# A change to a kernel

A Trainium2 kernel in Tile for eight cores. Each change is traced through the code before it is run; then its result is given, and at the end why.

## The inputs

From the reference program:

~~~python
kernel_name = 'mk_prb_d1_jaxref_r4_0970cb'
_drawn_inputs = setup_float32
def setup_float32(seed: int=0):
    np.random.seed(seed)
    _w = jnp.asarray
    def _L0_attn_setup():
        import jax, jax.numpy as jnp
        import numpy as np
        B, L, D = (2, 512, 256)
        H, HD = (16, 64)
        LD = 64
        key = jax.random.key(0)
        ks = jax.random.split(key, 6)
        s = lambda fan_in: 1.0 / np.sqrt(fan_in)
        x_bld = jax.random.normal(ks[0], (B, L, D), dtype=jnp.float32)
        Wq = jax.random.normal(ks[1], (D, H, HD), dtype=jnp.float32) * s(D)
        Wkv_down = jax.random.normal(ks[2], (D, LD), dtype=jnp.float32) * s(D)
        Wk_up = jax.random.normal(ks[3], (LD, H, HD), dtype=jnp.float32) * s(LD)
        Wv_up = jax.random.normal(ks[4], (LD, H, HD), dtype=jnp.float32) * s(LD)
        Wout = jax.random.normal(ks[5], (H, HD, D), dtype=jnp.float32) * s(H * HD)
        return {'x_bld': x_bld, 'Wq': Wq, 'Wkv_down': Wkv_down, 'Wk_up': Wk_up, 'Wv_up': Wv_up, 'Wout': Wout}
    _L0_attn_in = _L0_attn_setup()
    def _L0_ffn_setup():
        import jax, jax.numpy as jnp
        import numpy as np
        D_MODEL = 256
        key = jax.random.key(0)
        k_x, k_w, k_a1, k_a2 = jax.random.split(key, 4)
        x = jax.random.normal(k_x, (4, 512, D_MODEL), dtype=jnp.float32)
        weight = jax.random.normal(k_w, (D_MODEL, D_MODEL), dtype=jnp.float32) * 0.02
        aux_weight1 = jax.random.normal(k_a1, (D_MODEL, D_MODEL), dtype=jnp.float32) * 0.02
        aux_weight2 = jax.random.normal(k_a2, (D_MODEL, D_MODEL), dtype=jnp.float32) * 0.02
        bias = jnp.zeros((D_MODEL,), dtype=jnp.float32)
        return {'x': x, 'weight': weight, 'aux_weight1': aux_weight1, 'aux_weight2': aux_weight2, 'bias': bias}
    _L0_ffn_in = _L0_ffn_setup()
    _d = {'L0_attn_x_bld': _L0_attn_in['x_bld'], 'L0_attn_Wq': _L0_attn_in['Wq'], 'L0_attn_Wkv_down': _L0_attn_in['Wkv_down'], 'L0_attn_Wk_up': _L0_attn_in['Wk_up'], 'L0_attn_Wv_up': _L0_attn_in['Wv_up'], 'L0_attn_Wout': _L0_attn_in['Wout'], 'L0_ffn_weight': _L0_ffn_in['weight'], 'L0_ffn_aux_weight1': _L0_ffn_in['aux_weight1'], 'L0_ffn_aux_weight2': _L0_ffn_in['aux_weight2'], 'L0_ffn_bias': _L0_ffn_in['bias']}
    _x0 = _d['L0_attn_x_bld']
    _d['L0_attn_x_bld'] = jax.random.normal(jax.random.fold_in(jax.random.key(0), 1), (8, 1024, 256), dtype=_x0.dtype)
    del _x0
    return _d
def setup_float32(seed=0):
    import zlib
    import numpy as np
    out = dict(_drawn_inputs(seed))
    spreads = {'L0_ffn_bias': (0.0, 0.1)}
    factors = {}
    for name, (base, spread) in spreads.items():
        noise = np.random.default_rng([zlib.crc32(name.encode()), seed]).standard_normal(out[name].shape)
        drawn = base * np.exp(spread * noise) if base else spread * noise
        out[name] = jnp.asarray(drawn.astype(out[name].dtype))
    for name, factor in factors.items():
        out[name] = (out[name] * factor).astype(out[name].dtype)
    return out
def setup_inputs():
    return {k: jnp.asarray(v).astype(jnp.bfloat16) for k, v in setup_float32(0).items()}
~~~

## The kernel

This version passes the check below.

~~~python
import concourse.tile as tile
from concourse import bass, mybir
from concourse.libnrt import PhysicalAddress
from concourse.replica_groups import get_dma_mask_from_physical, logical_to_physical_core_id
BF = mybir.dt.bfloat16
F32 = mybir.dt.float32
ACT = mybir.ActivationFunctionType
ALU = mybir.AluOpType
ET = mybir.EngineType
NC = 4
ORDER = (3, 2, 1, 0)
LAST = ORDER[-1]
def input_shard_spec():
    return {"L0_attn_x_bld": (("core_a", "core_b", "hbm"), None, None)}
def kernel(tc, ins, outs):
    nc = tc.nc
    x = ins["L0_attn_x_bld"]
    out = outs[0]
    with (
        tc.sbuf_pool(name="const", bufs=1) as cp,
        tc.sbuf_pool(name="work", bufs=2) as wp,
        tc.sbuf_pool(name="pp", bufs=8) as pp,
        tc.psum_pool(name="ps", bufs=1) as sps,
        tc.psum_pool(name="po", bufs=1) as ops,
        tc.psum_pool(name="pm", bufs=1) as mps,
    ):
        msgs = [[2 * c, 2 * c + 1] for c in ORDER[:-1]] + [[2 * LAST], [2 * LAST + 1]]
        recv = [cp.tile([128, 8, len(m), 256], BF, name=f"recv{i}") for i, m in enumerate(msgs)]
        with tc.collective(replica_groups=[list(range(8))], shared_outs=[r[:] for r in recv], sems=NC + 1) as cc:
            with tc.manual_schedule(engines={ET.PE, ET.Activation, ET.DVE, ET.Pool}):
                body(tc, nc, cc, ins, x, out, recv, cp, wp, pp, sps, ops, mps)
def body(tc, nc, cc, ins, x, out, recv, cp, wp, pp, sps, ops, mps):
    warm = cp.tile([128, 512], BF, name="warm")
    nc.vector.memset(warm[:], 0.0)
    x_sb = cp.tile([128, 8, 256], BF, name="x_sb")
    xr = x[0].rearrange("(t p) d -> p t d", p=128)
    kw_sb = cp.tile([64, 1024], BF, name="kw_sb")
    wv_sb = cp.tile([64, 1024], BF, name="wv_sb")
    wq_sb = cp.tile([128, 2, 1024], BF, name="wq_sb")
    wqr = ins["L0_attn_Wq"].rearrange("(c p) h k -> p c (h k)", p=128)
    wd_sb = cp.tile([128, 2, 2, 64], BF, name="wd_sb")
    wdr = ins["L0_attn_Wkv_down"].rearrange("(c p) l -> p c l", p=128)
    wo_sb = cp.tile([128, 8, 256], BF, name="wo_sb")
    w1_sb = cp.tile([128, 2, 256], BF, name="w1_sb")
    w2_sb = cp.tile([128, 2, 256], BF, name="w2_sb")
    w3_sb = cp.tile([128, 2, 256], BF, name="w3_sb")
    bias_sb = cp.tile([128, 256], BF, name="bias_sb")
    ident = cp.tile([128, 128], BF, name="ident")
    def ld_x(i, eng):
        eng.dma_start(out=x_sb[:, 2 * i:2 * i + 2, :], in_=xr[:, 2 * i:2 * i + 2, :])
    ld_x(3, nc.sync)
    nc.scalar.dma_start(out=kw_sb[:], in_=ins["L0_attn_Wk_up"].rearrange("c h k -> c (h k)"))
    ld_x(0, nc.sync)
    nc.scalar.dma_start(out=wq_sb[:, :, 0:512], in_=wqr[:, :, 0:512])
    ld_x(1, nc.sync)
    nc.scalar.dma_start(out=wd_sb[:, :, 0, :], in_=wdr)
    ld_x(2, nc.sync)
    nc.sync.dma_start(out=wq_sb[:, :, 512:1024], in_=wqr[:, :, 512:1024])
    nc.sync.dma_start(out=wv_sb[:], in_=ins["L0_attn_Wv_up"].rearrange("c h k -> c (h k)"))
    nc.sync.dma_start(out=wo_sb[:], in_=ins["L0_attn_Wout"].rearrange("(j s) k o -> (s k) j o", s=2))
    nc.sync.dma_start(out=w1_sb[:], in_=ins["L0_ffn_weight"].rearrange("(c p) o -> p c o", p=128))
    nc.sync.dma_start(out=w2_sb[:], in_=ins["L0_ffn_aux_weight1"].rearrange("(c p) o -> p c o", p=128))
    nc.sync.dma_start(out=w3_sb[:], in_=ins["L0_ffn_aux_weight2"].rearrange("(c p) o -> p c o", p=128))
    nc.sync.dma_start(out=bias_sb[:], in_=ins["L0_ffn_bias"][None, :].to_broadcast([128, 256]))
    nhalf = cp.tile([128, 2], F32, name="nhalf")
    nc.gpsimd.memset(nhalf[:], -0.5)
    nc.gpsimd.memset(ident[:], 1.0)
    nc.gpsimd.affine_select(out=ident[:], in_=ident[:], pattern=[[-1, 128]], compare_op=ALU.is_equal,
                            fill=0.0, base=0, channel_multiplier=1)
    wkbd = cp.tile([128, 8, 128], BF, name="wkbd")
    wvbd = cp.tile([128, 8, 128], BF, name="wvbd")
    nc.vector.memset(wkbd[:], 0.0)
    nc.vector.memset(wvbd[:], 0.0)
    lat_aug = cp.tile([128, 8, 65], BF, name="lat_aug")
    nc.vector.memset(lat_aug[:, :, 64:65], 1.0)
    flip = [0]
    def stage(shape, dt):
        flip[0] += 1
        n = ("m", "s0", "o", "s1", "s2")[flip[0] % 5]
        return {"m": mps, "o": ops}.get(n, sps).tile(shape, dt, name=n)
    def stage2(shape, dt):
        flip[0] += 1
        return (mps, sps)[flip[0] % 2].tile(shape, dt, name=("m", "s2")[flip[0] % 2])
    def stage_m(shape, dt):
        return ops.tile(shape, dt, name="o")
    def misc(shape, dt):
        return mps.tile(shape, dt, name="m")
    st = cp.tile([128, 8, 6], F32, name="st")
    mv = cp.tile([128, 8, 2], F32, name="mv")
    rstd = cp.tile([128, 8, 1], F32, name="rstd")
    xn = cp.tile([128, 8, 256], BF, name="xn")
    xnT = cp.tile([128, 2, 1024], BF, name="xnT")
    def ln_stats(i):
        for t in (2 * i, 2 * i + 1):
            nc.vector.bn_stats(out=st[:, t, :], in_=x_sb[:, t, :])
            nc.vector.bn_aggr(out=mv[:, t, :], in_=st[:, t, :])
        t2 = slice(2 * i, 2 * i + 2)
        nc.gpsimd.tensor_scalar_add(rstd[:, t2, :], mv[:, t2, 1:2], 1e-5)
        nc.gpsimd.tensor_tensor(out=rstd[:, t2, :], in0=rstd[:, t2, :], in1=nhalf[:, :, None], op=ALU.pow)
    def ln_norm(i, eng):
        for t in (2 * i, 2 * i + 1):
            eng.tensor_scalar(out=xn[:, t, :], in0=x_sb[:, t, :], scalar1=mv[:, t, 0:1],
                              scalar2=rstd[:, t, :], op0=ALU.subtract, op1=ALU.mult)
    def evac(eng, out_, in_):
        if eng == "A":
            nc.scalar.copy(out=out_, in_=in_)
        else:
            nc.vector.tensor_copy(out=out_, in_=in_)
    def xn_t(i, alloc, eng):
        pt = alloc([128, 2, 2, 128], BF)
        for c in range(2):
            for k in range(2):
                nc.tensor.transpose(pt[:, c, k, :], xn[:, 2 * i + k, c * 128:(c + 1) * 128], ident[:])
        evac(eng, xnT[:, :, i * 256:(i + 1) * 256], pt[:].rearrange("p c k q -> p c (k q)"))
    wqT = cp.tile([128, 8, 2, 128], BF, name="wqT")
    wqk = cp.tile([128, 2, 8, 128], BF, name="wqk")
    wvo = cp.tile([128, 8, 256], BF, name="wvo")
    w12T = cp.tile([128, 2, 256], BF, name="w12T")
    w1T = cp.tile([128, 2, 256], BF, name="w1T")
    wf = cp.tile([128, 2, 256], BF, name="wf")
    xf = cp.tile([128, 8, 256], F32, name="xf")
    def kv_t(dst, src, alloc, engs):
        pt = alloc([128, 8, 64], BF)
        for j in range(8):
            nc.tensor.transpose(pt[:, j, :], src[:, j * 128:(j + 1) * 128], ident[0:64, 0:64])
        for a in range(2):
            for s in range(2):
                h = slice(s * 64, s * 64 + 64)
                evac(engs[a], dst[h, 4 * a:4 * a + 4, h], pt[h, 4 * a:4 * a + 4, :])
    def wq_t(jj, alloc, eng):
        pt = alloc([128, 2, 2, 128], BF)
        for k in range(2):
            for c in range(2):
                nc.tensor.transpose(pt[:, k, c, :], wq_sb[:, c, (2 * jj + k) * 128:(2 * jj + k + 1) * 128], ident[:])
        evac(eng, wqT[:, 2 * jj:2 * jj + 2].rearrange("p a b c -> p (a b c)"), pt[:].rearrange("p a b c -> p (a b c)"))
    def wqk_mm(half, c, alloc, eng):
        pw = alloc([128, 4, 128], F32)
        for i in range(4):
            j = 4 * half + i
            nc.tensor.matmul(pw[:, i, :], lhsT=wqT[:, j, c, :], rhs=wkbd[:, j, :], start=True, stop=True)
        evac(eng, wqk[:, c, 4 * half:4 * half + 4, :], pw[:])
    latT = cp.tile([128, 1024], BF, name="latT")
    def lat(i, alloc, engs):
        pl = alloc([128, 384], F32)
        q = slice(i * 256, i * 256 + 256)
        for c in range(2):
            nc.tensor.matmul(pl[:, 0:256], lhsT=wd_sb[:, c, :, :].rearrange("p a l -> p (a l)"),
                             rhs=xnT[:, c, q], start=(c == 0), stop=(c == 1))
        for k in range(2):
            t = 2 * i + k
            for c in range(2):
                nc.tensor.matmul(pl[:, 256 + 64 * k:320 + 64 * k], lhsT=xnT[:, c, t * 128:(t + 1) * 128],
                                 rhs=wd_sb[:, c, 0, :], start=(c == 0), stop=(c == 1))
        evac(engs[0], latT[:, q], pl[:, 0:256])
        evac(engs[1], lat_aug[:, 2 * i:2 * i + 2, 0:64], pl[:, 256:384].rearrange("p (a b) -> p a b", a=2))
    def wvo_mm(i, eng="D"):
        pw = misc([128, 2, 256], F32)
        for k in range(2):
            nc.tensor.matmul(pw[:, k, :], lhsT=wvbd[:, 2 * i + k, :], rhs=wo_sb[:, 2 * i + k, :], start=True, stop=True)
        evac(eng, wvo[:, 2 * i:2 * i + 2], pw[:])
    def w1_t():
        pt = misc([128, 2, 2, 128], BF)
        for c in range(2):
            for k in range(2):
                nc.tensor.transpose(pt[:, k, c, :], w1_sb[:, c, k * 128:(k + 1) * 128], ident[:])
        nc.vector.tensor_copy(out=w1T[:].rearrange("p a b -> p (a b)"), in_=pt[:].rearrange("p a b c -> p (a b c)"))
    def wf_mm(dst, lh, rh):
        pw = misc([128, 2, 256], F32)
        for m in range(2):
            for c in range(2):
                nc.tensor.matmul(pw[:, m, :], lhsT=lh[:, c, m * 128:(m + 1) * 128], rhs=rh[:, c, :],
                                 start=(c == 0), stop=(c == 1))
        nc.vector.tensor_copy(out=dst[:], in_=pw[:])
    hbs = {}
    def ffn_a(i):
        pf = misc([128, 2, 256], F32)
        for k in range(2):
            for c in range(2):
                t = 2 * i + k
                nc.tensor.matmul(pf[:, k, :], lhsT=xnT[:, c, t * 128:(t + 1) * 128], rhs=wf[:, c, :],
                                 start=(c == 0), stop=(c == 1))
        hbs[i] = wp.tile([128, 2, 256], F32, name="hb")
        nc.vector.tensor_add(hbs[i][:], pf[:], bias_sb[:, None, :].to_broadcast([128, 2, 256]))
    def ffn_b(i):
        nc.scalar.activation(out=hbs[i][:], in_=hbs[i][:], func=ACT.Tanh)
        nc.gpsimd.tensor_add(xf[:, 2 * i:2 * i + 2, :], hbs[i][:], x_sb[:, 2 * i:2 * i + 2, :])
    qT = cp.tile([128, NC, 8, 256], BF, name="qT")
    def qproj2(c, j, eng="D", alloc=misc):
        pq = alloc([128, 2, 256], F32)
        for i in range(2):
            for k in range(2):
                nc.tensor.matmul(pq[:, i, :], lhsT=wqk[:, k, j + i, :], rhs=xnT[:, k, c * 256:(c + 1) * 256],
                                 start=(k == 0), stop=(k == 1))
        evac(eng, qT[:, c, j:j + 2, :], pq[:])
    def qproj(c, j, pq):
        for k in range(2):
            nc.tensor.matmul(pq, lhsT=wqk[:, k, j, :], rhs=xnT[:, k, c * 256:(c + 1) * 256],
                             start=(k == 0), stop=(k == 1))
        return lambda: nc.vector.tensor_copy(out=qT[:, c, j, :], in_=pq)
    rall = cp.tile([128, NC, 8, 2, 2], F32, name="rall")
    outt = cp.tile([128, NC, 2, 256], BF, name="outt")
    ons = {c: cp.tile([128, 2, 8, 128], BF, name=f"on{c}") for c in range(NC)}
    oTs = {c: cp.tile([128, 8, 256], BF, name=f"oT{c}") for c in range(NC)}
    def y_half(c, qb):
        py = misc([128, 256], F32)
        for j in range(8):
            nc.tensor.matmul(py[:], lhsT=oTs[c][:, j, qb * 128:(qb + 1) * 128], rhs=wvo[:, j, :],
                             start=(j == 0), stop=(j == 7))
        nc.vector.tensor_add(outt[:, c, qb], py[:], xf[:, 2 * c + qb, :])
    def send(ci, c, tt):
        lo, hi = tt[0] - 2 * c, tt[-1] - 2 * c + 1
        for arm in tc.SwitchCoreId([ET.Pool, ET.SP], n=128):
            me = arm.logical % 8
            base = arm.logical - me
            dst = logical_to_physical_core_id(base, arm.node_id_4)
            dpa = PhysicalAddress.from_phys(dst, node_id=arm.node_id_4)
            if me == 0:
                orr = out.rearrange("b (t p) d -> p b t d", p=128)
                nc.sync.dma_start(out=orr[:, 0, tt[0]:tt[-1] + 1, :], in_=outt[:, c, lo:hi])
            else:
                mask = get_dma_mask_from_physical(arm.pa.phys, dst)
                cc.remote_dma(recv[ci][:, me], outt[:, c, lo:hi], remote_sem=cc.sems[ci],
                              pid=dpa.pnc, routing_id=dpa.rid, dma_engine_mask=mask)
    def receive(ci, tt, engs):
        for arm in tc.SwitchCoreId([ET.Pool, ET.SP, ET.Activation], n=128):
            me = arm.logical % 8
            base = arm.logical - me
            dst = logical_to_physical_core_id(base, arm.node_id_4)
            if me == 0:
                cc.wait_entry_barrier(synchronizes=[recv[ci][:]])
                inc = 0
                for r in range(1, 8):
                    p = logical_to_physical_core_id(base + r, arm.node_id_4)
                    inc += bin(get_dma_mask_from_physical(p, dst)).count("1")
                cc.wait_inc(cc.sems[ci], inc, acquire=[recv[ci][:]])
                orr = out.rearrange("b (t p) d -> p b t d", p=128)
                for i, t in enumerate(tt):
                    engs[i].dma_start(out=orr[:, 1:8, t, :], in_=recv[ci][:, 1:8, i, :])
    sflip = [0]
    def s_part(c, j, g):
        sflip[0] += 1
        n = sflip[0] % (2 if c == LAST else 3)
        sp = sps.tile([128, 2, 512], F32, name=f"s{n}")
        pt = pp.tile([128, 2, 512], BF, name="pt")
        if g < c:
            blocks = [(2 * g, 0, 0), (2 * g + 1, 256, 0)]
            w = 512
        else:
            blocks = [(2 * c, 0, 0), (2 * c + 1, 256, 128)]
            w = 384
        for kb, col, q0 in blocks:
            for s in range(2):
                h = slice(s * 64, s * 64 + 64)
                nc.tensor.matmul(sp[:, s, col:col + 256 - q0], lhsT=latT[h, kb * 128:(kb + 1) * 128],
                                 rhs=qT[h, c, j, q0:256], start=True, stop=True)
        nc.scalar.activation(out=pt[:, :, 0:w], in_=sp[:, :, 0:w], func=ACT.Exp, scale=0.125)
        if g == c:
            v = pt[:].rearrange("p s (b q) -> p s b q", b=2)[:, :, :, 0:128]
            nc.gpsimd.affine_select(out=v, in_=v, pattern=[[0, 2], [0, 2], [1, 128]], compare_op=ALU.is_ge,
                                    fill=0.0, base=0, channel_multiplier=-1)
        return pt, blocks
    pos = {}
    seen = {}
    def pv_part(c, j, pt, blocks):
        first = (c, j) not in pos
        if first:
            pos[c, j] = ops.tile([128, 2, 2, 65], F32, name="o")
            seen[c, j] = 0
        po = pos[c, j]
        for kb, col, q0 in blocks:
            for qb in range(q0 // 128, 2):
                for s in range(2):
                    o = col + qb * 128 - q0
                    nc.tensor.matmul(po[:, qb, s, :], lhsT=pt[:, s, o:o + 128], rhs=lat_aug[:, kb, :],
                                     start=first, stop=True, skip_group_check=True)
                    first = False
        seen[c, j] += 1
        if seen[c, j] == c + 1:
            nc.vector.reciprocal(out=rall[:, c, j], in_=po[:, :, :, 64])
            nc.vector.tensor_mul(ons[c][:, :, j, :].rearrange("p b (s k) -> p b s k", s=2), po[:, :, :, 0:64],
                                 rall[:, c, j][:, :, :, None].to_broadcast([128, 2, 2, 64]))
            return True
        return False
    def tr(items, extra=()):
        pt = misc([128, 2, 2, 256], BF)
        for i, (c, j) in enumerate(items):
            for qb in range(2):
                nc.tensor.transpose(pt[:, 0, i, qb * 128:(qb + 1) * 128], ons[c][:, qb, j, :], ident[:])
        ev = [f(pt[:, 1].bitcast(F32).rearrange("p a b -> p (a b)")) for f in extra]
        for i, (c, j) in enumerate(items):
            nc.vector.tensor_copy(out=oTs[c][:, j, :], in_=pt[:, 0, i, :])
        for e in ev:
            e()
    ws = sps.tile([128, 2, 512], F32, name="s2")
    for _ in range(6):
        nc.tensor.matmul(ws[:, 0, :], lhsT=warm[:, 0:128], rhs=warm[:], start=True, stop=True)
    def dummy(n):
        pd = mps.tile([128, 256], F32, name="m")
        for _ in range(n):
            nc.tensor.matmul(pd[:], lhsT=warm[:, 0:128], rhs=warm[:, 0:256], start=True, stop=True)
    ln_stats(3)
    kv_t(wkbd, kw_sb, stage, "AA")
    wq_t(0, stage, "A")
    wq_t(1, stage, "A")
    ln_stats(0)
    nc.gpsimd.tensor_copy(out=wd_sb[:, :, 1, :], in_=wd_sb[:, :, 0, :])
    ln_norm(3, nc.vector)
    xn_t(3, stage, "A")
    ln_stats(1)
    wqk_mm(0, 0, stage, "A")
    wqk_mm(0, 1, stage, "A")
    ln_norm(0, nc.vector)
    xn_t(0, stage, "A")
    ln_stats(2)
    lat(3, stage, "DD")
    qproj2(3, 0, "A", stage)
    ln_norm(1, nc.vector)
    lat(0, stage, "DD")
    xn_t(1, stage, "A")
    ln_norm(2, nc.vector)
    G = []
    for c in ORDER:
        for j in range(8):
            G += [(c, j, g) for g in [c] + list(range(c))]
    B = [G[i:i + 2] for i in range(0, len(G), 2)]
    nb = len(B)
    start = {c: min(b for b in range(nb) if any(g[0] == c for g in B[b])) for c in ORDER}
    fill = {}
    def L(f, *a):
        return lambda *b: f(*a, *b)
    PRE, MID, POST = 0, 1, 2
    ext = {}
    def put(b, pos, f):
        fill.setdefault((b, pos), []).append(f)
    def place(slots, fs):
        n = len(slots)
        for i, f in enumerate(fs):
            put(*slots[(i * n) // len(fs)], f)
    c1, c2, c3 = (start[c] for c in ORDER[1:])
    put(0, POST, L(lat, 1, misc, "DD"))
    put(0, POST, L(xn_t, 2, stage_m, "D"))
    put(0, POST, L(lat, 2, misc, "DD"))
    put(0, POST, L(wq_t, 2, stage_m, "D"))
    put(1, PRE, L(wq_t, 3, misc, "D"))
    put(1, PRE, L(qproj2, 3, 2, "D", stage_m))
    put(1, POST, L(wqk_mm, 1, 0, misc, "D"))
    put(2, PRE, L(wqk_mm, 1, 1, misc, "D"))
    put(3, POST, L(qproj2, 3, 4))
    put(4, PRE, L(qproj2, 3, 6))
    for k in range(NC - 1):
        for j in range(8):
            ext[ORDER[k], j] = L(qproj, ORDER[k + 1], j)
    place([(b, PRE) for b in range(6, c1 + 1, 2)][:6],
          [L(kv_t, wvbd, wv_sb, misc, "DD"), L(w1_t), L(wvo_mm, 0), L(wf_mm, w12T, w2_sb, w1T), L(wvo_mm, 1),
           L(wf_mm, wf, w12T, w3_sb)])
    sl = [(c1, PRE)]
    for b in range(c1, c2, 3):
        sl += [(b + 1, POST), (b + 2, MID)]
    place(sl, [L(wvo_mm, 2), L(wvo_mm, 3), L(ffn_a, 3), L(ffn_a, 2), L(y_half, 3, 0), L(y_half, 3, 1),
               L(ffn_a, 1), L(ffn_a, 0)])
    for i, d in ((3, 4), (2, 6), (1, 11), (0, 13)):
        put(c1 + d, POST, L(ffn_b, i))
    put(c2 + 2, POST, L(y_half, 2, 0))
    put(c2 + 4, POST, L(y_half, 2, 1))
    put(c3 + 1, MID, L(y_half, 1, 0))
    put(c3 + 2, MID, L(y_half, 1, 1))
    for k, b in ((0, c2), (1, c2 + 7), (2, c3 + 4)):
        c = ORDER[k]
        put(b, POST, L(send, k, c, (2 * c, 2 * c + 1)))
    for k, b in ((0, c2 + 3), (1, c3 + 3), (2, c3 + 5)):
        c = ORDER[k]
        put(b, POST, L(receive, k, (2 * c, 2 * c + 1), (nc.sync, nc.sync)))
    ylast = {}
    def y_last(j):
        if j == 0:
            ylast[0] = sps.tile([128, 2, 256], F32, name="s2")
        for qb in range(2):
            nc.tensor.matmul(ylast[0][:, qb, :], lhsT=oTs[LAST][:, j, qb * 128:(qb + 1) * 128], rhs=wvo[:, j, :],
                             start=(j == 0 and qb == 0), stop=(j == 7), skip_group_check=True)
    pend = {}
    done, ys = [], []
    b = 0
    while b < nb or pend or done or ys:
        if b < nb:
            pend[b] = [(g, s_part(*g)) for g in B[b]]
        pv = sorted(pend.pop(b - 1, []), key=lambda z: (z[0][1], z[0][2] == z[0][0]))
        if done:
            tr(done, [ext[d] for d in done if d in ext])
        yn = [j for (c, j) in done if c == LAST]
        done = []
        for f in fill.pop((b, PRE), []):
            f()
        for i in range(2):
            if i < len(pv):
                (g, (pt, blocks)) = pv[i]
                if pv_part(g[0], g[1], pt, blocks):
                    done.append(g[:2])
            if i == 0:
                for j in ys:
                    y_last(j)
                for f in fill.pop((b, MID), []):
                    f()
        ys = yn
        for f in fill.pop((b, POST), []):
            f()
        b += 1
    assert not fill, fill
    c = LAST
    for qb in range(2):
        nc.vector.tensor_add(outt[:, c, qb], ylast[0][:, qb, :], xf[:, 2 * c + qb, :])
        send(NC - 1 + qb, c, (2 * c + qb,))
    receive(NC - 1, (2 * c,), (nc.sync,))
    receive(NC, (2 * c + 1,), (nc.scalar,))
~~~

## The check

Each version is built for the chip and then run in the instruction-level simulator with its race detector on. The run must end, and the outputs must be finite and agree with the reference within bounds. A version can fail by a data race, a semaphore race, a deadlock, NaN or inf, wrong values, a read of memory that it has not written, or a refusal by the build. The simulator fills memory that was never written with NaN and refuses most reads of bytes that still belong to an earlier tile. Tile gives a tile its slot at its first write; tiles of one tag take their slots in the order in which the code first writes them, while other ready work may be reordered; a deadlock over slots is found when the kernel is built. The race detector takes semaphore waits and drains, with what follows from them, as order. Queue order serves between TensorE's matmuls and transposes, except in the row-tile case below; on another engine it does not order a compute instruction's write after an earlier compute instruction's read, whatever the distance. It also counts as data races, when nothing orders them, two engines on one PSUM bank and 32-partition quadrant, reads included; two matmuls from different row tiles of one tiling mode into one bank and quadrant; and two Pool instructions in which different Q7 cores both read or both write the same 16 partitions, the cores being counted from each operand's start partition. A wait on an engine's compute instruction covers its earlier compute instructions. Most reads of SBUF or PSUM bytes last written under another tensor's name are refused, padding included.

## Change 1, to the kernel above

~~~diff
--- before.py
+++ after.py
@@ -264,7 +264,7 @@
     def pv_part(c, j, pt, blocks):
         first = (c, j) not in pos
         if first:
-            pos[c, j] = ops.tile([128, 2, 2, 65], F32, name="o")
+            pos[c, j] = (misc if c == LAST and j % 2 else stage_m)([128, 2, 2, 65], F32)
             seen[c, j] = 0
         po = pos[c, j]
         for kb, col, q0 in blocks:
@@ -371,43 +371,61 @@
         c = ORDER[k]
         put(b, POST, L(receive, k, (2 * c, 2 * c + 1), (nc.sync, nc.sync)))
     ylast = {}
+    def tail_tile():
+        if 0 not in ylast:
+            ylast[0] = sps.tile([128, 2, 512], F32, name="s2")
+        return ylast[0]
     def y_last(j):
-        if j == 0:
-            ylast[0] = sps.tile([128, 2, 256], F32, name="s2")
+        py = tail_tile()[:, 0, :].rearrange("p (b d) -> p b d", b=2)
         for qb in range(2):
-            nc.tensor.matmul(ylast[0][:, qb, :], lhsT=oTs[LAST][:, j, qb * 128:(qb + 1) * 128], rhs=wvo[:, j, :],
+            nc.tensor.matmul(py[:, qb, :], lhsT=oTs[LAST][:, j, qb * 128:(qb + 1) * 128], rhs=wvo[:, j, :],
                              start=(j == 0 and qb == 0), stop=(j == 7), skip_group_check=True)
+    tsl = [0]
+    def tr_last(items):
+        pt = tail_tile()[:, 1, :].bitcast(BF)
+        for (c, j) in items:
+            o = 256 * (tsl[0] % 4)
+            tsl[0] += 1
+            for qb in range(2):
+                nc.tensor.transpose(pt[:, o + qb * 128:o + (qb + 1) * 128], ons[c][:, qb, j, :], ident[:])
+            nc.vector.tensor_copy(out=oTs[c][:, j, :], in_=pt[:, o:o + 256])
     pend = {}
-    done, ys = [], []
+    done, older, ys = [], [], []
     b = 0
-    while b < nb or pend or done or ys:
+    while b < nb or pend or done or older or ys:
         if b < nb:
             pend[b] = [(g, s_part(*g)) for g in B[b]]
         pv = sorted(pend.pop(b - 1, []), key=lambda z: (z[0][1], z[0][2] == z[0][0]))
-        if done:
-            tr(done, [ext[d] for d in done if d in ext])
-        yn = [j for (c, j) in done if c == LAST]
-        done = []
+        if b > nb:
+            older, done = older + done, []
+        last = older and older[0][0] == LAST
+        if older and not last:
+            tr(older, [ext[d] for d in older if d in ext])
+        for j in ys:
+            y_last(j)
+        ys = []
         for f in fill.pop((b, PRE), []):
             f()
+        new = []
         for i in range(2):
             if i < len(pv):
                 (g, (pt, blocks)) = pv[i]
                 if pv_part(g[0], g[1], pt, blocks):
-                    done.append(g[:2])
+                    new.append(g[:2])
             if i == 0:
-                for j in ys:
-                    y_last(j)
+                if last:
+                    tr_last(older)
+                    ys = [j for (c, j) in older]
                 for f in fill.pop((b, MID), []):
                     f()
-        ys = yn
+        done, older = new, done
         for f in fill.pop((b, POST), []):
             f()
         b += 1
     assert not fill, fill
     c = LAST
     for qb in range(2):
-        nc.vector.tensor_add(outt[:, c, qb], ylast[0][:, qb, :], xf[:, 2 * c + qb, :])
+        nc.vector.tensor_add(outt[:, c, qb], tail_tile()[:, 0, 256 * qb:256 * qb + 256], xf[:, 2 * c + qb, :])
         send(NC - 1 + qb, c, (2 * c + qb,))
     receive(NC - 1, (2 * c,), (nc.sync,))
     receive(NC, (2 * c + 1,), (nc.scalar,))
~~~

### Trace

1. The diff, hunk by hunk.
 - `pv_part`: for `c == LAST` and odd `j`, the output tile comes from `misc` (tag "m", one bank) and no longer from tag "o".
 - `tail_tile`/`y_last`: tag "s2" becomes `[128, 2, 512]` F32, two banks. `y_last` accumulates in plane 0.
 - `tr_last`: new. It transposes into plane 1 viewed as BF, at `256 * (tsl[0] % 4)`, and DVE copies into `oTs[c]`.
 - Main loop: a second list `older` is added; `tr` now takes `older`; `y_last` moves ahead of PRE fills; `tr_last` sits at the middle; the lists shift by `done, older = new, done`.
 - Final adds read `tail_tile()[:, 0, ...]`.
 - The `put(...)` lines that place fills are not in the diff.

2. Schedule numbers. With `ORDER = (3, 2, 1, 0)`, G has 32 + 24 + 16 + 8 = 80 entries, so B has 40 pairs and `nb` = 40. `start` gives 0, 16, 28, 36, so `c1, c2, c3` = 16, 28, 36. `s_part` of `B[b]` runs at iteration b and its `pv_part` at b + 1.

3. Operands of the "m" and "s2" tiles. `[128, 2, 2, 65]` F32 is 1040 bytes, inside the one bank of tag "m". Tags s0, s1, s2 take two banks each, "o" one, "m" one: 8 in all, unchanged, since s2 was already `[128, 2, 512]` in `s_part`. Plane 1 as BF is 1024 elements, and four slots of 256 fill it exactly. The transposes are bf16 with unit step and even runs, which the Trainium skill's PSUM page gives as the case where each element lands at its own address. Space and form hold.

4. Can the odd-`j` tile in "m" block another "m" user? For c = 0, `seen[c, j] == c + 1` holds after the first call, so the matmuls, `reciprocal` and `tensor_mul` all come inside one `pv_part`. Between i = 0 and i = 1 the MID fill `y_half(1, ...)` takes "m" and finishes with its `tensor_add`. No "m" tile is held across another's first write, so there is no slot cycle.

5. Does "s2" overlap an earlier holder? For c = 0, `n = sflip[0] % 2` uses s0 and s1 only. The last s2 in `s_part` is at b ≤ 35 and its reader is the Exp of that same call. The first write of `tail_tile()` is at b = 39. The slot is free once that Exp is done.

6. Bank sharing in `tr_last`. Item 0: two transposes, then a DVE copy; item 1: transposes again in the same bank. Within one tile Tile serializes two engines on the same bank, so PE waits on the copy. `y_last` uses plane 0, another bank, and its readers come after all matmuls. A transpose clears written-bits only in its own bank, plane 1, so the open accumulation in plane 0 keeps its bits. This place closes.

7. End of the loop. `new` at 37 is (0,0),(0,1); at 38 (0,2),(0,3); at 39 (0,4),(0,5); at 40 (0,6),(0,7). `older` at iteration b is `new` of b - 2, so `tr_last` runs at 39 (slots 0, 1) and 40 (slots 2, 3). At b = 41, `b > nb` makes `older` the four items 4 to 7 (slots 0 to 3). `y_last` runs for j = 0,1 at 40, 2,3 at 41, 4 to 7 at 42. `start` is on j = 0, qb = 0 only. All eight j are consumed before the final adds.

8. Does the one-iteration delay of `tr` starve `qproj` in `ext`? (1,j) occupies `B[28 + j]`, pv at 29 + j, `tr` now at 31 + j. `s_part(0, j)` is at 36 + j//2. For j = 7: `tr` at 38, score at 39. For j = 6: 37 against 39. For c = 2 to 1: (2,7) ends in `B[27]`, pv 28, `tr` 30, while `s_part(1, 7)` is at 35. For c = 3 to 2: (3,7) `tr` 18, and `s_part(2, 7)` reaches `B[26]`. Every qT slice is written before its read.

9. Does the delay starve the `y_half` fills, which read all eight `oTs[c][:, j, ...]`?
 - c = 3: `sl` puts `y_half(3, 0)` at (21, MID), `tr` of (3,7) at 18. Fine.
 - c = 2: `put(c2 + 2, POST, L(y_half, 2, 0))` is iteration 30 POST, and `tr` of (2,7) opens iteration 30. Just in time.
 - c = 1: `put(c3 + 1, MID, L(y_half, 1, 0))` is iteration 37 MID. (1,7) is G[70], G[71], hence `B[35]`, pv at 36, `new` of 36. At the end of 36, `done` = [(1,7)] and `older` = [(1,6)]. Iteration 37 therefore runs `tr` on (1,6) only, and (1,7) waits until 38.

10. Following that read. In iteration 37 the loop `for j in range(8)` in `y_half` issues, at j = 7, a matmul with `lhsT=oTs[1][:, 7, 0:128]`. The only writer of that slice is `nc.vector.tensor_copy(out=oTs[c][:, j, :], ...)` in `tr`, traced one iteration later. Before the change `tr(done, ...)` at the start of 37 wrote it. `oT1` is a const tile with its own name, no memset covers it, and nothing else writes it. Tile can only order the later copy after this read, as a write after a read. The order of the code on PE under `manual_schedule` is the printed one, so the read comes first on every schedule.

11. `y_half(1, 1)` at 38 MID follows `tr` of (1,7) at the start of 38, so only qb = 0 is hit. The bytes are never-written SBUF, so NaN would otherwise reach `outt[:, 1, 0]`.

12. Forecast. The tail rearrangement closes on every count tried. The fault is in an unchanged fill that relied on the old lag: `y_half(1, 0)` at iteration 37 reads the j = 7 slice of `oT1` before its only write. It is certain, and it is met as a read of unwritten memory before any NaN is judged in an output.

Verdict before the run: it reads memory that it has not written, or goes out of bounds (chance of passing: 4 in 100).

### Result

The version read memory that it had not written, or went out of bounds.

~~~text
concourse.bass_interp.WorkerFailure: Worker process crashed during simulation: 2 (exit code 1), 3 (exit code 1), 4 (exit code 1), 5 (exit code 1), 6 (exit code 1), 7 (exit code 1), 8 (exit code 1)
Worker 2 raised RuntimeError: Attempt to read data for sbuf tensor oT1_180 (id: 48) accessed memory that's uninitialized
(The other workers' errors are in this exception's `raised`, and on stderr.)
~~~

## Trying a fix

Steps 9 and 10 found this fault. `oT1_180` is the const tile `oT1`, named in the error of worker 2; the text of the other workers' errors is not printed. `y_half(1, 0)` at iteration 37 has to follow the `tr` of (1,7) at 38, so its fill line moves while the new lag stays.

~~~diff
--- before.py
+++ after.py
@@ -363,5 +363,5 @@
     put(c2 + 2, POST, L(y_half, 2, 0))
     put(c2 + 4, POST, L(y_half, 2, 1))
-    put(c3 + 1, MID, L(y_half, 1, 0))
+    put(c3 + 2, PRE, L(y_half, 1, 0))
     put(c3 + 2, MID, L(y_half, 1, 1))
     for k, b in ((0, c2), (1, c2 + 7), (2, c3 + 4)):
~~~

At 38 `tr` writes the j = 7 slice of `oT1` before PRE fills run, so both halves read written bytes, and the send of chunk 1 stays later, at 40. Tag "m" is then taken by `tr`, both `y_half` calls and the tile of (0,3) in turn, each read out before the next first write. Space is unchanged. The remaining risk is a fault in the tail at 39 to 42, which the failed run may not have reached. Chance of passing: 90 in 100.

The patched version passed the check.

The pass confirms that the read at 38 PRE finds the j = 7 slice written, and that the check accepts the tail at 39 to 42, the last uncertainty of the forecast; the patched version was not run on a chip. The patch cures the fault and keeps the whole change. It gives up only the earlier place of `y_half(1, 0)`, between the two `pv_part` calls of 37.

## Why change 1 failed

The rule comes from the message and the code: SBUF bytes may not be read as a matmul's operand before any write. In the passing kernel `tr(done, ...)` transposed (1,7) at the start of 37, ahead of MID, and so protected the read. A chip would be harmed too (not run): the code feeds leftover bytes into `outt[:, 1, 0]`, which `send` delivers.

The trace in hindsight. The forecast was right. Steps 9 and 10 decided it, and they hold when recounted. Step 10 also leans on how `manual_schedule` behaves, which is not printed, but its conclusion does not need that: the only write of the slice is traced after the read, so Tile orders that write after the read, and the read comes first on every schedule. The pass of the patched version shows that the check accepts the tail, the shared "m" tag and the delayed `qproj`, which steps 4 to 8 had closed. Step 11's narrowing to qb = 0 follows from the count, and the patch agrees with it: it left `y_half(1, 1)` at 38 MID and passed. No second fault showed.

To carry over. When a change delays the step that fills a buffer by one loop trip, recount every fill placed at a fixed iteration that reads that buffer, including those the diff leaves alone, down to the last index.
